# A change to a kernel

A Trainium2 kernel in raw Bass. Each change is traced through the code before it is run; then its result is given, and at the end why.

## The inputs

From the reference program:

~~~python
kernel_name = 'mk_recurrent_d1_jaxref_r8_2f2a8e'
~~~

The reference program's inputs, by name, type and shape:

~~~text
L0_attn_hidden_states: float32 [4, 256, 512]
L0_attn_W_in: float32 [2048, 512]
L0_attn_conv_w: float32 [1024, 4]
L0_attn_conv_b: float32 [1024]
L0_attn_Wx: float32 [64, 1024]
L0_attn_dt_ln_w: float32 [32]
L0_attn_b_ln_w: float32 [16]
L0_attn_c_ln_w: float32 [16]
L0_attn_Wdt: float32 [1024, 32]
L0_attn_dt_bias: float32 [1024]
L0_attn_A: float32 [1024, 16]
L0_attn_D_param: float32 [1024]
L0_attn_W_out: float32 [512, 1024]
L0_ffn_gate_w: float32 [8, 512]
L0_ffn_gate_b: float32 [8]
L0_ffn_expert_w: float32 [8, 512, 512]
L0_ffn_expert_b: float32 [8, 512]
~~~

## The kernel

This version passes the check below. Parts that the changes do not touch are left out, as marked.

~~~python
import concourse.bass as bass
from concourse import mybir
from contextlib import ExitStack
F32 = mybir.dt.float32
U32 = mybir.dt.uint32
ALU = mybir.AluOpType
ACT = mybir.ActivationFunctionType
AX = mybir.AxisListType
P = 128
BATCHES, STEPS, HID = 4, 256, 512
CHAN, STATES, TAPS, RANK = 1024, 16, 4, 32
SSM = RANK + 2 * STATES
EXPERTS = 8
TOKENS = BATCHES * STEPS
TT = TOKENS // P
TB = STEPS // P
KT = HID // P
JT = CHAN // P
UNITS = BATCHES * JT
NC = 4
CH = STATES // NC
CW = NC * STEPS
CHUNKS = UNITS * CH
GJ = 4
GW = TB * CHAN // GJ
ETILES = TT + EXPERTS - 1
SLOTS = ETILES * P
LN_EPS, RMS_EPS = 1e-5, 1e-6
PAIRS = UNITS // 2
BP = JT // 2
R_STATE, R_U, R_DELTA, R_YD = 6, 12, 4, 16
POOLED = 1
PRODUCT_AHEAD = 3
B_LOAD_AT = (27, 27, 29, 30)
C_ID, C_TRI, C_ONE = 0, P, 2 * P
C_GRP = 3 * P
C_IOTA = C_GRP + SSM
C_IOTA8 = C_IOTA + EXPERTS
C_STEP = C_IOTA8 + EXPERTS
C_TILE = C_STEP + EXPERTS
C_MASK = C_TILE + ETILES
C_ALL = C_MASK + EXPERTS * TT
V_TAP, V_CB, V_DTB, V_D, V_A = 0, TAPS, TAPS + 1, TAPS + 2, TAPS + 3
V_ALL = V_A + STATES
SUM = 2
U_AT = ((), (2, 4, 9, 20), (0, 3, 6, 19), (3, 15, 17, 18))
G_AT = ((3, 4), (6, 8, 11, 19), (1, 4, 10, 18), (4, 6, 13, 17))
X_AT = (0, 23, 22, 22)
SILU_AT = (6, 23, 21, 21)
E_AT = (13, 15, 18, 21, 25, 27, 30, 31, 34, 39, 42, 45, 48, 52, 56)
O_AT = ((60, 65, 74, 75), (84, 87, 90, 101), (107, 113, 119, 121))
GATHER_AT, SILU_ROWS_AT = (58, 79, 100), (62, 85, 105)
LAST_O_AT = (116, 125)
AFTER = dict(TA=1, UA=2, UC=2, GA=1, XA=1, EV=1, BA=1, OM=2,
             XS=1, XM=1, XR=2, XP=2, XN=3)
BEFORE = dict(D=8, DX=7, DE=6, DP=6, DW=5, DM=3)
XT_BEFORE, Y_AFTER, B_AFTER = 2, 1, 2
ROUTE_AT = (3, 3, 4, 4)
SCATTER_AT, SCATTER_EVERY = 5, 1
FIRST = ("XM", "XS", "UA", "FG", "OL", "E", "DP", "T", "XN", "G", "UC", "OM", "XR", "XP", "D", "XT", "X",
         "CH", "B", "LG", "U", "BL", "RT", "RO", "TA", "DE", "DW", "RP", "OF", "GA", "SC", "OA", "O", "DX", "SU",
         "OP", "LN", "XA", "Y", "BA", "BE", "DM", "EV", "OQ")
LAST = CHUNKS + SUM + Y_AFTER + 2
def timetable():
    at = {q: [] for q in range(-1, LAST + 1)}
    def put(q, *task):
        at[q].append(task)
    at[-1] = [("LN", 0), ("LN", 1), ("LF", 0), ("LF", 1), ("T", 0), ("T", 1), ("TA", 0), ("TA", 1),
# ... lines 69 to 74 left out
    at[0] = [("T", 2), ("TA", 2), ("T", 3), ("LG", 0), ("LG", 1), ("LF", 7), ("TA", 3), ("G", 0, 1), ("T", 4), ("TA", 4), ("GA", 0, 1), ("T", 5), ("TA", 5),
             ("LG", 2), ("T", 6), ("TA", 6), ("T", 7), ("TA", 7), ("LG", 3), ("LG", 4)]
    at[1] = [("LG", 5)]
    at[2] = [("LG", 6), ("LG", 7)]
# ... lines 79 to 100 left out
            for n in range(BP):
                put(base + SILU_AT[b], "SU", BP * b + n)
            put(base + X_AT[b], "X", b)
            for stage in ("XS", "XM", "XR", "XP", "XN"):
                put(base + X_AT[b] + AFTER[stage], stage, b)
        put(base + SILU_AT[b], "SG", b)
    for q, stage in zip(ROUTE_AT, ("CH", "RT", "RO", "RP")):
        put(q, stage)
    for n in range(TT):
        put(SCATTER_AT + n * SCATTER_EVERY // 2, "SC", n)
    for k, q in enumerate(E_AT):
        put(q - XT_BEFORE, "XT", k)
        put(q - XT_BEFORE + AFTER["XA"], "XA", k)
# ... lines 114 to 132 left out
    for tt in range(TB):
        put(LAST_O_AT[tt], "OP", tt)
    for q in range(1, LAST + 1):
        at[q].sort(key=lambda t: FIRST.index("SU" if t[0] in ("SG", "SF") else t[0]))
    return at
TIMES = timetable()
PLAN = [(q, TIMES[q]) for q in range(-1, LAST + 1)]
ORDER = [t for _, ts in PLAN for t in ts]
PE_KINDS = ("T", "U", "X", "XM", "D", "G", "RT", "XT", "E", "B", "O", "OP")
JOBS = [t for t in ORDER if t[0] in PE_KINDS]
SPARE_BANKS = {("U", 2): "wp", ("U", 3): "yp"}
WARM = (3, 1)
BANK, BEFORE_IN_BANK, _had = {}, {}, [None, None]
for _t in JOBS:
    if _t in SPARE_BANKS:
        continue
    _b = 1 - BANK[("OP", 0)] if ("OP", 0) in BANK else len(BANK) % 2
    BANK[_t], BEFORE_IN_BANK[_t], _had[_b] = _b, _had[_b], _t
def pooled(q):
    return q >= CH and q % CH == POOLED
def b_loads(b, c):
    return 16 * (b if c == 0 else b + 1)
def on_vector(chunks):
    return chunks - on_gpsimd(chunks)
def on_gpsimd(chunks):
    return sum(map(pooled, range(chunks)))
def ordinal(task):
    return [t for t in ORDER if t[0] == task[0]].index(task)
def ssm_moe_program(nc, x, w_u, w_g, chan, w_x, w_dt, norm_w, gate_b, gate_w, exp_w, exp_b, w_out, consts, out):
    xs = nc.dram_tensor("tokens_by_expert", (SLOTS, HID), F32, kind="Internal").ap()
    ys = nc.dram_tensor("expert_rows", (SLOTS, HID), F32, kind="Internal").ap()
    bc = nc.dram_tensor("bc_by_state", (BATCHES, 2 * STATES * STEPS), F32, kind="Internal").ap()
    ctx = ExitStack()
    with ctx:
        def sb(name, shape, dt=F32):
            return ctx.enter_context(nc.sbuf_tensor(name, shape, dt))
        def pb(name, shape):
            return ctx.enter_context(nc.psum_tensor(name, shape, F32))
        def sem(name):
            return ctx.enter_context(nc.semaphore(name))
        cst = sb("cst", [P, C_ALL])
        ident = cst[:, C_ID:C_ID + P]
# ... lines 175 to 187 left out
        ur = sb("ur", [P, R_U, STEPS])
        dl = sb("dl", [P, R_DELTA, STEPS])
        spx = sb("spx", [P, 2 * STEPS])
        ud = sb("ud", [P, 2, STEPS])
        wsb = sb("wsb", [P, 2 * STEPS])
        st = sb("st", [P, R_STATE, CW])
        bb = sb("bb", [P, STATES * STEPS])
        cb = sb("cb", [P, STATES * STEPS])
        gt = sb("gt", [P, 2, TB, CHAN])
        ygt = sb("ygt", [P, 2, TB, P])
        yd = sb("yd", [P, R_YD, STEPS])
        xg = sb("xg", [P, 2, HID])
        xgt = sb("xgt", [P, KT, P])
        ebr = sb("ebr", [P, 2, HID])
        yr = sb("yr", [P, HID])
        fg = sb("fg", [P, TB, HID])
        xr = sb("xr", [P, TB, HID])
        stats = sb("stats", [P, TT, 6])
        mv = sb("mv", [P, TT, 2])
        rstd = sb("rstd", [P, TT])
        half = sb("half", [P, 4])
        sq = sb("sq", [SSM, STEPS])[:, :]
        nt = sb("nt", [SSM, STEPS])
        NE = EXPERTS * TT
        at, scratch = 0, {}
# ... lines 213 to 219 left out
        ek = sb("ek", [P, ETILES], U32)
# ... lines 221 to 228 left out
        l_cst, l_ch, l_rw, l_lnw, l_wx, l_wdt, l_gw, l_wg, l_wo = (sem(n) for n in (
            "l_cst", "l_ch", "l_rw", "l_lnw", "l_wx", "l_wdt", "l_gw", "l_wg", "l_wo"))
        l_b = [sem(f"l_b{c}") for c in range(CH)]
        l_c = [sem(f"l_c{c}") for c in range(CH)]
        l_xg = [sem(f"l_xg{s}") for s in range(2)]
        l_e = [sem(f"l_e{s}") for s in range(2)]
        l_xr = [sem(f"l_xr{t}") for t in range(TB)]
        l_fg = [sem(f"l_fg{t}") for t in range(TT)]
        s_zero, s_bc, s_scat = sem("s_zero"), sem("s_bc"), sem("s_scat")
        s_ys = sem("s_ys")
        s_out = [sem(f"s_out{t}") for t in range(TB)]
        exp_done, wb_done, pb_done, scan_done, cm_done, nsum_done = (sem(n) for n in (
            "exp_done", "wb_done", "pb_done", "scan_done", "cm_done", "nsum_done"))
        filled = {n: sem(f"filled_{n}") for n in PE_KINDS + ("LG", "BL", "OQ", "OL")}
        freed = {n: sem(f"freed_{n}") for n in PE_KINDS[:-1] + ("LG", "BL")}
        cleared, zeroed, const_half = sem("cleared"), sem("zeroed"), sem("const_half")
        var_done, rstd_done, xn_done = sem("var_done"), sem("rstd_done"), sem("xn_done")
        ua_done, tap_done = sem("ua_done"), sem("tap_done")
        silu_u, silu_g, silu_f, ud_done = sem("silu_u"), sem("silu_g"), sem("silu_f"), sem("ud_done")
        sq_done, ms_done = sem("sq_done"), sem("ms_done")
        rms_log, rms_done = sem("rms_log"), sem("rms_done")
        spx_done, spe_done, spl_done = sem("spx_done"), sem("spe_done"), sem("spl_done")
# ... lines 251 to 253 left out
        delta_done, w_done, wp_done = sem("delta_done"), sem("w_done"), sem("wp_done")
# ... lines 255 to 258 left out
        def state(q):
            return st[:, q % R_STATE, :].rearrange("p (n t) -> p n t", n=NC)
        def bank(task):
            if task in SPARE_BANKS:
                return {"wp": wp, "yp": yp}[SPARE_BANKS[task]]
            return mp[BANK[task]]
        def pair(ring, p, size):
            at = 2 * p % size
            return ring[:, at:at + 2, :].rearrange("p u t -> p (u t)")
        last_pair = wp[:, 0:STEPS], dA[0][:, 0:STEPS]
        def rows_of(b, tt):
            return fg[:, tt, :] if b < 2 else gt[:, 0, b - 2, tt * HID:(tt + 1) * HID]
        @block.sync
        def _(sp):
            def x_tile(t):
                return x[t * P:(t + 1) * P, :]
# ... lines 275 to 284 left out
            def store_bc(b):
                sp.wait_ge(freed["XM"], b + 1)
                sp.dma_start(bc[b].rearrange("(s t) -> s t", t=STEPS), nt[RANK:SSM, :]).then_inc(s_bc, 16)
            def load_bc(b, c, which):
                sp.wait_ge(s_bc, 16 * (b + 1))
                last = CH * JT * b - CH + c
                if which == 0:
                    if b and c == POOLED:
                        sp.wait_ge(pb_done, on_gpsimd(last + 1))
                    elif b:
                        sp.wait_ge(wb_done, on_vector(last + 1))
                    src = bc[b, c * CW:(c + 1) * CW]
                    sp.dma_start(bb[:, c * CW:(c + 1) * CW], src.partition_broadcast(P)).then_inc(l_b[c], 16)
                else:
                    if b:
                        sp.wait_ge(cm_done, last + 1)
                    src = bc[b, (CH + c) * CW:(CH + c + 1) * CW]
                    sp.dma_start(cb[:, c * CW:(c + 1) * CW], src.partition_broadcast(P)).then_inc(l_c[c], 16)
            def load_expert_tokens(k):
                if k == 0:
                    sp.wait_ge(s_scat, 16 * TT)
                if k >= 2:
                    sp.wait_ge(filled["XT"], k - 1)
                sp.dma_start(xg[:, k % 2, :], xs[k * P:(k + 1) * P, :]).then_inc(l_xg[k % 2], 16)
            def load_expert_weights(k):
                s = k % 2
                if k == 0:
                    sp.wait_ge(s_scat, 16 * TT)
                    sp.wait_ge(freed["T"], TT)
                if k >= 2:
                    sp.wait_ge(filled["E"], k - 1)
                    sp.wait_ge(freed["E"], k - 1)
                e = sp.value_load(ek[0:1, k:k + 1], min_val=0, max_val=EXPERTS - 1)
                sp.dma_start(ew[:, s, :, :], exp_w[bass.ds(e, 1), :, :, :].rearrange("o p k h -> (o p) k h")).then_inc(l_e[s], 16)
                sp.dma_start(ebr[:, s, :], exp_b[bass.ds(e, 1), :].broadcast_to([P, HID])).then_inc(l_e[s], 16)
            def store_expert_tile(k):
                sp.wait_ge(freed["E"], k + 1)
                sp.dma_start(ys[k * P:(k + 1) * P, :], yr[:, :]).then_inc(s_ys, 16)
            def load_residual(b, tt):
                if b:
                    sp.wait_ge(s_out[tt], 16 * b)
                else:
                    sp.wait_ge(s_zero, 16)
                sp.dma_start(xr[:, tt, :], x_tile(TB * b + tt)).then_inc(l_xr[tt], 16)
# ... lines 329 to 331 left out
            for q, tasks in PLAN[1:]:
# ... lines 333 to 338 left out
                for t in tasks:
# ... lines 340 to 343 left out
                        load_residual(0, 1)
                    if t == ("SC", TT - 1):
                        sp.wait_ge(routed, 1)
                        for k in range(2):
                            load_expert_tokens(k)
                            load_expert_weights(k)
                    if t[0] == "XA" and t[1] + 2 < ETILES:
                        load_expert_tokens(t[1] + 2)
                    if t[0] == "EV":
                        store_expert_tile(t[1])
                        if t[1] + 2 < ETILES:
                            load_expert_weights(t[1] + 2)
                        if t[1] == ETILES - 1:
                            sp.wait_ge(filled["E"], ETILES)
                            sp.dma_start(wo, w_out).then_inc(l_wo, 16)
                    if t[0] == "OA":
                        _, ob, tt = t
# ... lines 361 to 369 left out
            for tt, done in ((1, tail_done), (0, out_done)):
                sp.wait_ge(done, 1 if tt else TB * (BATCHES - 1) + 1)
                row = (TB * (BATCHES - 1) + tt) * P
                sp.dma_start(out[row:row + P, :], xr[:, tt, :]).then_inc(s_out[tt], 16)
# ... lines 374 to 376 left out
        def _(pool):
            pool.memset(half[:, :], -0.5).then_inc(const_half, 1)
            pool.wait_ge(const_half, 1)
            def product(q):
                i, c = divmod(q, CH)
                pool.wait_ge(l_b[c], b_loads(i // JT, c))
                pool.wait_ge(w_done, i // 2 + 1)
                if q >= R_STATE:
                    pool.wait_ge(nsum_done, q - R_STATE + 1)
                nc.gpsimd.tensor_tensor(state(q), wsb[:, (i % 2) * STEPS:(i % 2 + 1) * STEPS].unsqueeze(1).broadcast_to([P, NC, STEPS]),
                                        bb[:, c * CW:(c + 1) * CW].rearrange("p (n t) -> p n t", n=NC),
                                        ALU.mult).then_inc(pb_done, 1)
            for q, tasks in PLAN:
                if 0 <= q < CHUNKS:
# ... lines 391 to 395 left out
                    if q == 0:
                        pool.wait_ge(zeroed, 1)
                        pool.dma_start(xs.rearrange("(k p) h -> p k h", p=P),
                                       xr[:, 0:1, :].broadcast_to([P, ETILES, HID])).then_inc(s_zero, 16)
                    if pooled(q + PRODUCT_AHEAD) and q + PRODUCT_AHEAD < CHUNKS:
                        product(q + PRODUCT_AHEAD)
                for t in tasks:
# ... lines 403 to 420 left out
                    if t[0] == "DW":
                        p = t[1]
                        if p == 0:
                            pool.wait_ge(delta_done, 1)
                            pool.wait_ge(silu_u, 1)
                            nc.gpsimd.tensor_tensor(wsb[:, STEPS:2 * STEPS], dl[:, 1, :], ur[:, 1, :], ALU.mult).then_inc(w_done, 1)
                            continue
                        pool.wait_ge(delta_done, p + 1)
                        pool.wait_ge(silu_u, p + 1)
                        if p:
                            pool.wait_ge(wp_done, p)
                            pool.wait_ge(pb_done, on_gpsimd(2 * CH * p))
                        nc.gpsimd.tensor_tensor(wsb[:, :], pair(dl, p, R_DELTA), pair(ur, p, R_U), ALU.mult).then_inc(w_done, 1)
                    if t[0] == "SC":
                        if t[1] == 0:
                            pool.wait_ge(routed, 1)
                            pool.wait_ge(s_zero, 16)
                            pool.wait_ge(xn_done, TT)
                        pool.indirect_dma_start(xs, bass.IndirectOffsetOnAxis(ap=slot[:, t[1]:t[1] + 1], axis=0),
                                                xn[:, t[1], :], None).then_inc(s_scat, 16)
                    if t[0] == "FG":
                        b = t[1]
                        if b == 0:
                            pool.wait_ge(s_ys, 16 * ETILES)
                        if b == 1:
                            pool.wait_ge(out_done, TB * b)
# ... lines 447 to 463 left out
        def _(act):
# ... lines 465 to 469 left out
            act.dma_start(gw[:, :, :], gate_w).then_inc(l_gw, 16)
            act.dma_start(rw[:, :], gate_b.broadcast_to([P, EXPERTS])).then_inc(l_rw, 16)
            nc.scalar.preload_act_table_set("silu_and_others")
            act.wait_ge(l_ch, 16)
# ... lines 474 to 489 left out
            def skip(i):
                act.wait_ge(silu_u, i // 2 + 1)
                if i >= 2:
                    act.wait_ge(nsum_done, CH * (i - 2) + 1)
                j = i % JT
                nc.scalar.activation(ud[:, i % 2, :], ur[:, i % R_U, :], ACT.Copy,
                                     scale=ch[:, j, V_D:V_D + 1]).then_inc(ud_done, 1)
            def softplus_half(h, m, abs_done, relu_done, exp_done, log_done):
                s = spx[:, h * STEPS:(h + 1) * STEPS]
                nc.scalar.activation(s, m, ACT.Abs, bias=ch[:, h, V_DTB:V_DTB + 1]).then_inc(abs_done, 1)
                nc.scalar.activation(dl[:, h, :], m, ACT.Relu, bias=ch[:, h, V_DTB:V_DTB + 1]).then_inc(relu_done, 1)
                act.wait_ge(abs_done, 1)
                nc.scalar.activation(s, s, ACT.Exp, scale=-1.0).then_inc(exp_done, 1)
                act.wait_ge(exp_done, 1)
                nc.scalar.activation(s, s, ACT.Ln, bias=1.0).then_inc(log_done, 1)
            def softplus_first_half():
                act.wait_ge(dt_half, 1)
                softplus_half(0, bank(("D", 0))[:, 0:STEPS], abs_half, relu_half, exp_half, log_half)
            def softplus_second_half():
                act.wait_ge(filled["D"], 1)
                softplus_half(1, yp[:, 0:STEPS], spx_done, freed["D"], spe_done, spl_done)
            def table(name):
                nc.scalar.preload_act_table_set(name)
            silus = ("SU", "SG", "SF")
            for q, tasks in PLAN:
                if 0 <= q < CHUNKS:
                    if q == 0:
                        exps(0)
# ... lines 518 to 524 left out
                for at, t in enumerate(tasks):
                    n = ordinal(t)
                    if t == ("DX", 0):
                        softplus_first_half()
                        continue
                    if q >= 0 and t[0] in silus and (not at or tasks[at - 1][0] not in silus):
                        table("silu_and_others")
                    job = {"TA": "T", "UA": "U", "XS": "X", "GA": "G", "XA": "XT", "BA": "B", "DX": "D"}.get(t[0])
                    if job:
                        act.wait_ge(filled[job], n + 1)
                        m = bank((job,) + t[1:])
                    if t[0] == "TA":
                        nc.scalar.activation(xnt[:, :, t[1] * P:(t[1] + 1) * P],
                                             m[:, 0:KT * P].rearrange("p (k c) -> p k c", k=KT), ACT.Copy
                                             ).then_inc(freed["T"], 1)
                    if t[0] == "UA":
                        p = t[1]
                        if p >= R_U // 2:
                            before = p - R_U // 2
                            act.wait_ge(w_done, before + 1)
                            if before == 0:
                                act.wait_ge(wp_done, 1)
                            act.wait_ge(ud_done, 2 * before + 2)
                            act.wait_ge(filled["X"], before // BP + 1)
                        for h in range(2):
                            j = (2 * p + h) % JT
                            last = nc.scalar.activation(ur[:, (2 * p + h) % R_U, :], m[:, h * STEPS:(h + 1) * STEPS],
                                                        ACT.Identity, scale=ch[:, j, TAPS - 1:TAPS],
                                                        bias=ch[:, j, V_CB:V_CB + 1])
                        last.then_inc(ua_done, 1)
                    if t[0] == "XS":
                        b = t[1]
                        if b >= 1:
                            act.wait_ge(freed["XM"], b)
                            act.wait_ge(filled["D"], BP * b)
                            act.wait_ge(s_bc, 16 * b)
                        nc.scalar.activation(sq[:, :], m[0:SSM, 0:STEPS], ACT.Square).then_inc(sq_done, 1)
                        nc.scalar.activation(nt[:, :], m[0:SSM, 0:STEPS], ACT.Copy).then_inc(freed["X"], 1)
                    if t[0] == "XP":
                        act.wait_ge(ms_done, n + 1)
                        nc.scalar.activation(sq[:, :], sq[:, :], ACT.Ln).then_inc(rms_log, 1)
                        act.wait_ge(rms_log, n + 1)
                        nc.scalar.activation(sq[:, :], sq[:, :], ACT.Exp, scale=-0.5).then_inc(rms_done, 1)
                    if t[0] == "GA":
                        _, b, g = t
# ... lines 570 to 572 left out
                        nc.scalar.activation(gt[:, b % 2, tt, col:col + GW], m[:, 0:GW],
                                             ACT.Copy).then_inc(freed["G"], 1)
                    if t[0] == "XA":
                        if n:
                            act.wait_ge(filled["E"], n)
                        nc.scalar.activation(xgt[:, :, :], m[:, 0:KT * P].rearrange("p (k c) -> p k c", k=KT),
                                             ACT.Copy).then_inc(freed["XT"], 1)
                    if t[0] == "BA":
                        p = t[1]
                        if 2 * p >= R_YD:
                            act.wait_ge(filled["O"], 2 * TB * (p // BP - 1))
                        nc.scalar.activation(pair(yd, p, R_YD), m[:, 0:2 * STEPS], ACT.Copy).then_inc(freed["B"], 1)
                    if t[0] == "BE":
                        act.wait_ge(filled["BL"], t[1] + 1)
                        nc.scalar.activation(yd[:, (UNITS - 2 + t[1]) % R_YD, :], last_pair[t[1]], ACT.Copy
                                             ).then_inc(freed["BL"], 1)
# ... lines 589 to 622 left out
                    if t[0] == "DM" and t[1]:
                        p = t[1]
                        act.wait_ge(w_done, p + 1)
                        act.wait_ge(wb_done, on_vector(2 * CH * p))
                        nc.scalar.activation(wp[:, :], wsb[:, :], ACT.Copy).then_inc(wp_done, 1)
                    if t[0] == "DE":
                        p = t[1]
                        act.wait_ge(spx_done, p + 1)
                        nc.scalar.activation(spx[:, :], spx[:, :], ACT.Exp, scale=-1.0).then_inc(spe_done, 1)
                        act.wait_ge(spe_done, p + 1)
                        nc.scalar.activation(spx[:, :], spx[:, :], ACT.Ln, bias=1.0).then_inc(spl_done, 1)
        @block.vector
        def _(dve):
            links = [0]
            def link(ins):
                links[0] += 1
                ins.then_inc(chain, 1)
                dve.wait_ge(chain, links[0])
# ... lines 641 to 644 left out
            def product(q):
                i, c = divmod(q, CH)
                if q // (CH * JT) == 0 and c == 0:
                    dve.wait_ge(b_copied, 1)
                else:
                    dve.wait_ge(l_b[c], b_loads(i // JT, c))
                if i == 0:
                    dve.wait_ge(w_half, 1)
                else:
                    dve.wait_ge(wp_done, i // 2 + 1)
                if q >= R_STATE:
                    dve.wait_ge(nsum_done, q - R_STATE + 1)
                nc.vector.tensor_tensor(state(q), wp[:, (i % 2) * STEPS:(i % 2 + 1) * STEPS].unsqueeze(1).broadcast_to([P, NC, STEPS]),
                                        bb[:, c * CW:(c + 1) * CW].rearrange("p (n t) -> p n t", n=NC),
                                        ALU.mult).then_inc(wb_done, 1)
            def scan(q):
                dve.wait_ge(exp_done, q + 1)
                if pooled(q):
                    dve.wait_ge(pb_done, on_gpsimd(q + 1))
                else:
                    dve.wait_ge(wb_done, on_vector(q + 1))
                nc.vector.tensor_tensor_scan(st[:, q % R_STATE, :], dA[q % 2][:, :], st[:, q % R_STATE, :], 0.0,
                                             ALU.mult, ALU.add).then_inc(scan_done, 1)
            def layernorm(t):
                dve.wait_ge(l_x[t], 16)
                link(nc.vector.bn_stats(stats[:, t, :], xn[:, t, :]))
                link(nc.vector.bn_aggr(mv[:, t, :], stats[:, t, :]))
                nc.vector.tensor_scalar(mv[:, t, 1:2], mv[:, t, 1:2], LN_EPS, None, ALU.add).then_inc(var_done, 1)
            def normalise(t):
                dve.wait_ge(rstd_done, t + 1)
                nc.vector.tensor_scalar(xn[:, t, :], xn[:, t, :], mv[:, t, 0:1], rstd[:, t:t + 1],
                                        ALU.subtract, ALU.mult).then_inc(xn_done, 1)
# ... lines 677 to 691 left out
                def v(a):
                    return a[:, :].rearrange("p (t e) -> p t e", e=EXPERTS)
                def by_expert(a):
                    return a.unsqueeze(1).broadcast_to([P, TT, EXPERTS])
                def by_tile(a):
                    return a.unsqueeze(2).broadcast_to([P, TT, EXPERTS])
# ... lines 698 to 708 left out
            def route(m):
                nc.vector.tensor_copy(cnt[:, :], m[:, 0:2 * NE]).then_inc(freed["RT"], 1)
                dve.wait_ge(freed["RT"], 1)
                et = "p (e t) -> p e t"
# ... lines 713 to 725 left out
            def place():
# ... lines 727 to 738 left out
                link(nc.vector.tensor_reduce(lg[:, 0:ETILES], cmp, AX.X, ALU.add))
                nc.vector.tensor_scalar(ek[:, :], lg[:, 0:ETILES], float(EXPERTS - 1), None, ALU.min).then_inc(routed, 1)
            def copy_first_b():
                dve.wait_ge(b_spread, 1)
                nc.vector.tensor_copy(bb[:, 0:CW], dA[1][:, :]).then_inc(b_copied, 1)
                dve.wait_ge(b_copied, 1)
                nc.vector.memset(dA[1][:, :].rearrange("p (n t) -> p n t", n=NC)[:, :, 0:1], 0.0).then_inc(cleared, 1)
            def first_w(unit, delta, done):
                dve.wait_ge(delta, 1)
                dve.wait_ge(silu_u, 1)
                dve.wait_ge(freed["U"], 3)
                nc.vector.tensor_tensor(wp[:, unit * STEPS:(unit + 1) * STEPS], dl[:, unit, :], ur[:, unit, :],
                                        ALU.mult).then_inc(done, 1)
            for q, tasks in PLAN:
                if 0 <= q < CHUNKS:
                    if q == 0:
                        product(0)
                    scan(q)
                    if q == 0:
                        product(1)
                        first_w(1, delta_done, wp_done)
                    if q + 2 < CHUNKS and not pooled(q + 2):
                        product(q + 2)
                for t in tasks:
                    n = ordinal(t)
                    job = {"UC": "U", "XR": "XM", "RO": "RT", "EV": "E", "OM": "O"}.get(t[0])
                    if job:
                        dve.wait_ge(filled[job], n + 1)
                        m = bank((job,) + t[1:])
                    if t[0] == "LN":
# ... lines 769 to 777 left out
                    if t[0] == "XR":
                        nc.vector.tensor_scalar(sq[:, :], m[0:SSM, 0:STEPS], RMS_EPS, None, ALU.add).then_inc(ms_done, 1)
                    if t[0] == "XN":
                        if n == 0:
# ... lines 782 to 791 left out
                        nc.vector.scalar_tensor_tensor(out=nt[:, :], in0=r, scalar=lnw[:, 0:1], in1=nt[:, :],
                                                       op0=ALU.mult, op1=ALU.mult).then_inc(freed["XM"], 1)
                    if t[0] == "CH":
                        dve.wait_ge(l_cst, 16)
                        dve.wait_ge(l_rw, 16)
                        dve.wait_ge(filled["LG"], TT)
                        choose(logits)
                    if t[0] == "RO":
# ... lines 800 to 804 left out
                    if t[0] == "Y":
                        i = t[1]
                        b, j = divmod(i, JT)
                        dve.wait_ge(nsum_done, CH * (i + 1))
                        dve.wait_ge(silu_g, b + 1)
                        if i >= 2:
                            dve.wait_ge(filled["B"], i // 2)
                        nc.vector.tensor_tensor(ygt[:, i % 2, :, :], ysum, gt[:, b % 2, :, j * P:(j + 1) * P],
                                                ALU.mult).then_inc(y_taken, 1)
                    if t[0] == "EV":
                        if n:
                            dve.wait_ge(s_ys, 16 * n)
                        nc.vector.tensor_tensor(yr[:, :], m[:, 0:HID], ebr[:, n % 2, :],
                                                ALU.add).then_inc(freed["E"], 1)
                    if t[0] == "OM":
                        _, b, tt, h = t
                        cols = slice(h * STEPS, (h + 1) * STEPS)
                        dve.wait_ge(silu_f, min(b, 2) + 1)
                        f = rows_of(b, tt)[:, cols]
                        nc.vector.tensor_tensor(f, m[:, 0:STEPS], f, ALU.mult).then_inc(freed["O"], 1)
                    if t[0] == "OF":
                        dve.wait_ge(filled["OL"], 1)
                        dve.wait_ge(silu_f, 3)
                        for tt in range(TB):
                            f = rows_of(BATCHES - 1, tt)
                            nc.vector.tensor_tensor(f, bank(("OP", tt))[:, 0:HID], f, ALU.mult).then_inc(tail_mul, 1)
                        dve.wait_ge(tail_mul, TB)
                        dve.wait_ge(l_xr[1], 16 * BATCHES)
                        nc.vector.tensor_tensor(xr[:, 1, :], xr[:, 1, :], f, ALU.add).then_inc(tail_done, 1)
        @block.tensor
        def _(pe):
            def mm(o, l, r, start, stop):
                return nc.tensor.matmul(o, l, r, start=start, stop=stop, skip_group_check=True)
            def flip(o, src, start=True, stop=True):
                return nc.tensor.matmul(o, src, ident, is_transpose=True, start=start, stop=stop, skip_group_check=True)
            def sum_states(q):
# ... lines 841 to 850 left out
                for n in range(NC):
                    for tt in range(TB):
                        at = n * STEPS + tt * P
                        last = flip(ysum[:, tt, :], st[:, q % R_STATE, at:at + P], start=False,
                                    stop=(c == CH - 1 and n == NC - 1))
                last.then_inc(nsum_done, 1)
            def warm(count):
                for _ in range(count):
                    mm(yp[:, 0:2 * P], ident, cst[:, 0:2 * P], True, True)
            pe.wait_ge(l_cst, 16)
            warm(WARM[0])
            for q, tasks in PLAN:
# ... lines 863 to 865 left out
                for t in tasks:
# ... lines 867 to 900 left out
                    if t[0] == "X":
                        b = t[1]
                        if n == 0:
                            pe.wait_ge(l_wx, 16)
                        for j in range(JT):
                            if j % 2 == 0:
                                pe.wait_ge(silu_u, BP * b + j // 2 + 1)
                            last = mm(m[0:SSM, 0:STEPS], wx[:, j, :], ur[:, (JT * b + j) % R_U, :], j == 0, j == JT - 1)
                    if t[0] == "XM":
                        pe.wait_ge(sq_done, n + 1)
                        last = mm(m[0:SSM, 0:STEPS], cst[0:SSM, C_GRP:C_GRP + SSM], sq[:, :], True, True)
                    if t[0] == "D":
                        p = t[1]
                        b = p // BP
                        if n == 0:
                            pe.wait_ge(l_wdt, 16)
                        pe.wait_ge(freed["XM"], b + 1)
                        for h in range(2):
                            j = (2 * p + h) % JT
                            if p == 0 and h:
                                last.then_inc(dt_half, 1)
                                pe.wait_ge(freed["U"], BP)
                                m = yp[:, :]
                            o = m[:, 0:STEPS] if p == 0 else m[:, h * STEPS:(h + 1) * STEPS]
# ... lines 925 to 947 left out
                    if t[0] == "XT":
                        pe.wait_ge(l_xg[n % 2], 16 * (n // 2 + 1))
                        for k in range(KT):
                            last = flip(m[:, k * P:(k + 1) * P], xg[:, n % 2, k * P:(k + 1) * P])
                    if t[0] == "E":
                        pe.wait_ge(freed["XT"], n + 1)
                        pe.wait_ge(l_e[n % 2], 32 * (n // 2 + 1))
                        for k in range(KT):
                            last = mm(m[:, 0:HID], xgt[:, k, :], ew[:, n % 2, k, :], k == 0, k == KT - 1)
                    if t[0] == "B":
                        p = t[1]
                        pe.wait_ge(y_taken, 2 * p + 2)
                        for h in range(2):
# ... lines 961 to 963 left out
                    if t[0] == "O":
                        _, b, tt, h = t
                        if n == 0:
                            pe.wait_ge(l_wo, 16)
                        pe.wait_ge(freed["B"], BP * (b + 1))
                        for j in range(JT):
                            last = mm(m[:, 0:STEPS], yd[:, (JT * b + j) % R_YD, tt * P:(tt + 1) * P],
                                      wo[:, j, h * STEPS:(h + 1) * STEPS], j == 0, j == JT - 1)
                    if t[0] == "BL":
                        h = t[1]
                        pe.wait_ge(y_taken, UNITS - 1 + h)
                        if h == 0:
                            pe.wait_ge(wb_done, on_vector(CHUNKS))
                        else:
                            pe.wait_ge(scan_done, CHUNKS - 1)
                        for tt in range(TB):
                            last = flip(last_pair[h][:, tt * P:(tt + 1) * P], ygt[:, h, tt, :])
                    if t[0] in ("OP", "OQ", "OL"):
# ... lines 982 to 990 left out
                        for tt, tiles in parts:
                            for j in tiles:
                                last = mm(bank(("OP", tt))[:, 0:HID],
                                          yd[:, (JT * (BATCHES - 1) + j) % R_YD, tt * P:(tt + 1) * P],
                                          wo[:, j, :], j == 0, j == JT - 1)
                    last.then_inc(filled[t[0]], 1)
                if sum_last and 0 <= q - SUM < CHUNKS:
                    sum_states(q - SUM)
# ... lines 999 to 1012 left out
def kernel(**inputs):
# ... lines 1014 to 1017 left out
    def tiled(a, tiles):
        return a.reshape(tiles, P, -1).transpose(1, 0, 2)
# ... lines 1020 to 1039 left out
    args = [nc.dram_tensor(k, v.shape, mybir.dt.from_np(v.dtype), kind="ExternalInput").ap() for k, v in arrays.items()]
    out = nc.dram_tensor("out", (TOKENS, HID), F32, kind="ExternalOutput").ap()
# ... lines 1042 to 1045 left out
~~~

## The check

Each version is built for the chip and then run in the instruction-level simulator with its race detector on. The run must end, and the outputs must be finite and agree with the reference within bounds. A version can fail by a data race, a semaphore race, a deadlock, NaN or inf, wrong values, a read of memory that it has not written, or a refusal by the build. The simulator fills memory that was never written with NaN and refuses most reads of bytes that still belong to an earlier tile. The race detector takes semaphore waits and drains, with what follows from them, as order. Queue order serves between TensorE's matmuls and transposes, except in the row-tile case below; on another engine it does not order a compute instruction's write after an earlier compute instruction's read, whatever the distance. It also counts as data races, when nothing orders them, two engines on one PSUM bank and 32-partition quadrant, reads included; two matmuls from different row tiles of one tiling mode into one bank and quadrant; and two Pool instructions in which different Q7 cores both read or both write the same 16 partitions, the cores being counted from each operand's start partition. A wait on an engine's compute instruction covers its earlier compute instructions. Most reads of SBUF or PSUM bytes last written under another tensor's name are refused, padding included.

## Change 1, to the kernel above

~~~diff
--- before.py
+++ after.py
@@ -30,6 +30,7 @@
 BP = JT // 2
 R_STATE, R_U, R_DELTA, R_YD = 6, 12, 4, 16
 POOLED = 1
+CROSSED, CROSSED_BATCHES, CROSS_AHEAD = CH - 1, (2, 3), 3
 PRODUCT_AHEAD = 3
 B_LOAD_AT = (27, 27, 29, 30)
 C_ID, C_TRI, C_ONE = 0, P, 2 * P
@@ -57,9 +58,9 @@
 XT_BEFORE, Y_AFTER, B_AFTER = 2, 1, 2
 ROUTE_AT = (3, 3, 4, 4)
 SCATTER_AT, SCATTER_EVERY = 5, 1
-FIRST = ("XM", "XS", "UA", "FG", "OL", "E", "DP", "T", "XN", "G", "UC", "OM", "XR", "XP", "D", "XT", "X",
+FIRST = ("XM", "XS", "UA", "PA", "BC", "WA", "FG", "OL", "E", "DP", "T", "XN", "G", "UC", "OM", "XR", "XP", "D", "XT", "X",
          "CH", "B", "LG", "U", "BL", "RT", "RO", "TA", "DE", "DW", "RP", "OF", "GA", "SC", "OA", "O", "DX", "SU",
-         "OP", "LN", "XA", "Y", "BA", "BE", "DM", "EV", "OQ")
+         "WT", "PB", "BT", "BD", "OP", "LN", "XA", "Y", "BA", "BE", "DM", "EV", "OQ")
 LAST = CHUNKS + SUM + Y_AFTER + 2
 def timetable():
     at = {q: [] for q in range(-1, LAST + 1)}
@@ -104,6 +105,17 @@
             for stage in ("XS", "XM", "XR", "XP", "XN"):
                 put(base + X_AT[b] + AFTER[stage], stage, b)
         put(base + SILU_AT[b], "SG", b)
+    for b in CROSSED_BATCHES:
+        put(CH * JT * (b - 1) + X_AT[b] + AFTER["XN"] + 1, "BT", b)
+        put(CH * JT * (b - 1) + X_AT[b] + AFTER["XN"] + 2, "BC", b)
+        put(CH * JT * b - 1, "BD", b)
+        for p in range(BP * b, BP * (b + 1)):
+            put(2 * CH * p - 3, "WT", p)
+            put(2 * CH * p - 2, "WA", p)
+        for i in range(JT * b, JT * (b + 1)):
+            for h in range(2):
+                put(CH * i + CROSSED - CROSS_AHEAD, "PB", i, h)
+                put(CH * i + CROSSED - CROSS_AHEAD + 1, "PA", i, h)
     for q, stage in zip(ROUTE_AT, ("CH", "RT", "RO", "RP")):
         put(q, stage)
     for n in range(TT):
@@ -138,7 +150,7 @@
 TIMES = timetable()
 PLAN = [(q, TIMES[q]) for q in range(-1, LAST + 1)]
 ORDER = [t for _, ts in PLAN for t in ts]
-PE_KINDS = ("T", "U", "X", "XM", "D", "G", "RT", "XT", "E", "B", "O", "OP")
+PE_KINDS = ("T", "U", "X", "XM", "D", "G", "RT", "XT", "E", "B", "O", "BT", "WT", "PB", "OP")
 JOBS = [t for t in ORDER if t[0] in PE_KINDS]
 SPARE_BANKS = {("U", 2): "wp", ("U", 3): "yp"}
 WARM = (3, 1)
@@ -150,10 +162,14 @@
     BANK[_t], BEFORE_IN_BANK[_t], _had[_b] = _b, _had[_b], _t
 def pooled(q):
     return q >= CH and q % CH == POOLED
+def crossed(q):
+    return q // (CH * JT) in CROSSED_BATCHES and q % CH == CROSSED
+def on_tensor(chunks):
+    return sum(map(crossed, range(chunks)))
 def b_loads(b, c):
     return 16 * (b if c == 0 else b + 1)
 def on_vector(chunks):
-    return chunks - on_gpsimd(chunks)
+    return chunks - on_gpsimd(chunks) - on_tensor(chunks)
 def on_gpsimd(chunks):
     return sum(map(pooled, range(chunks)))
 def ordinal(task):
@@ -191,14 +207,17 @@
         ud = sb("ud", [P, 2, STEPS])
         wsb = sb("wsb", [P, 2 * STEPS])
         st = sb("st", [P, R_STATE, CW])
+        wt = sb("wt", [P, 2, TB, P])
+        bt = sb("bt", [P, TB, NC])
         bb = sb("bb", [P, STATES * STEPS])
+        diag = bb[:, CROSSED * CW:(CROSSED + 1) * CW].rearrange("p (t n c) -> p t n c", t=TB, n=NC)
         cb = sb("cb", [P, STATES * STEPS])
         gt = sb("gt", [P, 2, TB, CHAN])
         ygt = sb("ygt", [P, 2, TB, P])
         yd = sb("yd", [P, R_YD, STEPS])
         xg = sb("xg", [P, 2, HID])
         xgt = sb("xgt", [P, KT, P])
-        ebr = sb("ebr", [P, 2, HID])
+        ebr = sb("ebr", [P, HID])
         yr = sb("yr", [P, HID])
         fg = sb("fg", [P, TB, HID])
         xr = sb("xr", [P, TB, HID])
@@ -232,6 +251,7 @@
         l_c = [sem(f"l_c{c}") for c in range(CH)]
         l_xg = [sem(f"l_xg{s}") for s in range(2)]
         l_e = [sem(f"l_e{s}") for s in range(2)]
+        l_eb = sem("l_eb")
         l_xr = [sem(f"l_xr{t}") for t in range(TB)]
         l_fg = [sem(f"l_fg{t}") for t in range(TT)]
         s_zero, s_bc, s_scat = sem("s_zero"), sem("s_bc"), sem("s_scat")
@@ -241,6 +261,7 @@
             "exp_done", "wb_done", "pb_done", "scan_done", "cm_done", "nsum_done"))
         filled = {n: sem(f"filled_{n}") for n in PE_KINDS + ("LG", "BL", "OQ", "OL")}
         freed = {n: sem(f"freed_{n}") for n in PE_KINDS[:-1] + ("LG", "BL")}
+        diag_done = sem("diag_done")
         cleared, zeroed, const_half = sem("cleared"), sem("zeroed"), sem("const_half")
         var_done, rstd_done, xn_done = sem("var_done"), sem("rstd_done"), sem("xn_done")
         ua_done, tap_done = sem("ua_done"), sem("tap_done")
@@ -289,6 +310,8 @@
                 sp.wait_ge(s_bc, 16 * (b + 1))
                 last = CH * JT * b - CH + c
                 if which == 0:
+                    if c == CROSSED and b in CROSSED_BATCHES:
+                        return
                     if b and c == POOLED:
                         sp.wait_ge(pb_done, on_gpsimd(last + 1))
                     elif b:
@@ -316,7 +339,11 @@
                     sp.wait_ge(freed["E"], k - 1)
                 e = sp.value_load(ek[0:1, k:k + 1], min_val=0, max_val=EXPERTS - 1)
                 sp.dma_start(ew[:, s, :, :], exp_w[bass.ds(e, 1), :, :, :].rearrange("o p k h -> (o p) k h")).then_inc(l_e[s], 16)
-                sp.dma_start(ebr[:, s, :], exp_b[bass.ds(e, 1), :].broadcast_to([P, HID])).then_inc(l_e[s], 16)
+            def load_expert_bias(k):
+                if k:
+                    sp.wait_ge(freed["E"], k)
+                e = sp.value_load(ek[0:1, k:k + 1], min_val=0, max_val=EXPERTS - 1)
+                sp.dma_start(ebr[:, :], exp_b[bass.ds(e, 1), :].broadcast_to([P, HID])).then_inc(l_eb, 16)
             def store_expert_tile(k):
                 sp.wait_ge(freed["E"], k + 1)
                 sp.dma_start(ys[k * P:(k + 1) * P, :], yr[:, :]).then_inc(s_ys, 16)
@@ -347,10 +374,14 @@
                         for k in range(2):
                             load_expert_tokens(k)
                             load_expert_weights(k)
+                            if k == 0:
+                                load_expert_bias(0)
                     if t[0] == "XA" and t[1] + 2 < ETILES:
                         load_expert_tokens(t[1] + 2)
                     if t[0] == "EV":
                         store_expert_tile(t[1])
+                        if t[1] + 1 < ETILES:
+                            load_expert_bias(t[1] + 1)
                         if t[1] + 2 < ETILES:
                             load_expert_weights(t[1] + 2)
                         if t[1] == ETILES - 1:
@@ -430,6 +461,8 @@
                         if p:
                             pool.wait_ge(wp_done, p)
                             pool.wait_ge(pb_done, on_gpsimd(2 * CH * p))
+                        if (p - 1) // BP in CROSSED_BATCHES:
+                            pool.wait_ge(filled["WT"], p - BP * CROSSED_BATCHES[0])
                         nc.gpsimd.tensor_tensor(wsb[:, :], pair(dl, p, R_DELTA), pair(ur, p, R_U), ALU.mult).then_inc(w_done, 1)
                     if t[0] == "SC":
                         if t[1] == 0:
@@ -508,6 +541,16 @@
             def softplus_second_half():
                 act.wait_ge(filled["D"], 1)
                 softplus_half(1, yp[:, 0:STEPS], spx_done, freed["D"], spe_done, spl_done)
+            def diagonals(b):
+                act.wait_ge(freed["BT"], CROSSED_BATCHES.index(b) + 1)
+                if b == CROSSED_BATCHES[0]:
+                    act.wait_ge(wb_done, on_vector(CH * JT * b))
+                else:
+                    act.wait_ge(filled["PB"], 2 * on_tensor(CH * JT * b))
+                for tt in range(TB):
+                    for n in range(NC):
+                        last = nc.scalar.activation(diag[:, tt, n, :], ident, ACT.Copy, scale=bt[:, tt, n:n + 1])
+                last.then_inc(diag_done, 1)
             def table(name):
                 nc.scalar.preload_act_table_set(name)
             silus = ("SU", "SG", "SF")
@@ -529,7 +572,9 @@
                         continue
                     if q >= 0 and t[0] in silus and (not at or tasks[at - 1][0] not in silus):
                         table("silu_and_others")
-                    job = {"TA": "T", "UA": "U", "XS": "X", "GA": "G", "XA": "XT", "BA": "B", "DX": "D"}.get(t[0])
+                    if t[0] == "BD":
+                        diagonals(t[1])
+                    job = {"BC": "BT", "WA": "WT", "PA": "PB", "TA": "T", "UA": "U", "XS": "X", "GA": "G", "XA": "XT", "BA": "B", "DX": "D"}.get(t[0])
                     if job:
                         act.wait_ge(filled[job], n + 1)
                         m = bank((job,) + t[1:])
@@ -552,12 +597,27 @@
                                                         ACT.Identity, scale=ch[:, j, TAPS - 1:TAPS],
                                                         bias=ch[:, j, V_CB:V_CB + 1])
                         last.then_inc(ua_done, 1)
+                    if t[0] == "BC":
+                        at = RANK + CROSSED * NC
+                        nc.scalar.activation(bt[:, :, :], m[:, 0:TB * SSM].rearrange("p (t s) -> p t s", t=TB)[:, :, at:at + NC],
+                                             ACT.Copy).then_inc(freed["BT"], 1)
+                    if t[0] == "WA":
+                        act.wait_ge(filled["PB"], 2 * on_tensor(2 * CH * t[1]))
+                        nc.scalar.activation(wt[:, :, :, :].rearrange("p u t c -> p (u t c)"), m[:, :],
+                                             ACT.Copy).then_inc(freed["WT"], 1)
+                    if t[0] == "PA":
+                        q, h = CH * t[1] + CROSSED, t[2]
+                        act.wait_ge(nsum_done, q - R_STATE + 1)
+                        nc.scalar.activation(st[:, q % R_STATE, h * 2 * STEPS:(h + 1) * 2 * STEPS], m[:, :],
+                                             ACT.Copy).then_inc(freed["PB"], 1)
                     if t[0] == "XS":
                         b = t[1]
                         if b >= 1:
                             act.wait_ge(freed["XM"], b)
                             act.wait_ge(filled["D"], BP * b)
                             act.wait_ge(s_bc, 16 * b)
+                            if b - 1 in CROSSED_BATCHES:
+                                act.wait_ge(filled["BT"], CROSSED_BATCHES.index(b - 1) + 1)
                         nc.scalar.activation(sq[:, :], m[0:SSM, 0:STEPS], ACT.Square).then_inc(sq_done, 1)
                         nc.scalar.activation(nt[:, :], m[0:SSM, 0:STEPS], ACT.Copy).then_inc(freed["X"], 1)
                     if t[0] == "XP":
@@ -659,7 +719,9 @@
                                         ALU.mult).then_inc(wb_done, 1)
             def scan(q):
                 dve.wait_ge(exp_done, q + 1)
-                if pooled(q):
+                if crossed(q):
+                    dve.wait_ge(freed["PB"], 2 * on_tensor(q + 1))
+                elif pooled(q):
                     dve.wait_ge(pb_done, on_gpsimd(q + 1))
                 else:
                     dve.wait_ge(wb_done, on_vector(q + 1))
@@ -757,7 +819,7 @@
                     if q == 0:
                         product(1)
                         first_w(1, delta_done, wp_done)
-                    if q + 2 < CHUNKS and not pooled(q + 2):
+                    if q + 2 < CHUNKS and not pooled(q + 2) and not crossed(q + 2):
                         product(q + 2)
                 for t in tasks:
                     n = ordinal(t)
@@ -814,7 +876,8 @@
                     if t[0] == "EV":
                         if n:
                             dve.wait_ge(s_ys, 16 * n)
-                        nc.vector.tensor_tensor(yr[:, :], m[:, 0:HID], ebr[:, n % 2, :],
+                        dve.wait_ge(l_eb, 16 * (n + 1))
+                        nc.vector.tensor_tensor(yr[:, :], m[:, 0:HID], ebr[:, :],
                                                 ALU.add).then_inc(freed["E"], 1)
                     if t[0] == "OM":
                         _, b, tt, h = t
@@ -906,6 +969,24 @@
                             if j % 2 == 0:
                                 pe.wait_ge(silu_u, BP * b + j // 2 + 1)
                             last = mm(m[0:SSM, 0:STEPS], wx[:, j, :], ur[:, (JT * b + j) % R_U, :], j == 0, j == JT - 1)
+                    if t[0] == "BT":
+                        pe.wait_ge(freed["XM"], t[1] + 1)
+                        for tt in range(TB):
+                            last = nc.tensor.matmul(m[:, tt * SSM:(tt + 1) * SSM], nt[:, tt * P:(tt + 1) * P], ident[0:SSM, 0:SSM],
+                                                    is_transpose=True, start=True, stop=True, skip_group_check=True)
+                    if t[0] == "WT":
+                        pe.wait_ge(w_done, t[1] + 1)
+                        for u in range(2):
+                            for tt in range(TB):
+                                at = u * STEPS + tt * P
+                                last = flip(m[:, (TB * u + tt) * P:(TB * u + tt + 1) * P], wsb[:, at:at + P])
+                    if t[0] == "PB":
+                        _, i, h = t
+                        pe.wait_ge(diag_done, CROSSED_BATCHES.index(i // JT) + 1)
+                        pe.wait_ge(freed["WT"], i // 2 - BP * CROSSED_BATCHES[0] + 1)
+                        o = m.rearrange("p (n t) -> p n t", n=2)
+                        for tt in range(TB):
+                            last = mm(o[:, :, tt * P:(tt + 1) * P], wt[:, i % 2, tt, :], diag[:, tt, 2 * h:2 * h + 2, :], True, True)
                     if t[0] == "XM":
                         pe.wait_ge(sq_done, n + 1)
                         last = mm(m[0:SSM, 0:STEPS], cst[0:SSM, C_GRP:C_GRP + SSM], sq[:, :], True, True)
@@ -951,7 +1032,7 @@
                             last = flip(m[:, k * P:(k + 1) * P], xg[:, n % 2, k * P:(k + 1) * P])
                     if t[0] == "E":
                         pe.wait_ge(freed["XT"], n + 1)
-                        pe.wait_ge(l_e[n % 2], 32 * (n // 2 + 1))
+                        pe.wait_ge(l_e[n % 2], 16 * (n // 2 + 1))
                         for k in range(KT):
                             last = mm(m[:, 0:HID], xgt[:, k, :], ew[:, n % 2, k, :], k == 0, k == KT - 1)
                     if t[0] == "B":
~~~

### Trace

1. The hunks in order.
- Constants: `CROSSED`=3, batches (2,3), `CROSS_AHEAD`=3.
- `FIRST`: PA, BC and WA go near the front; WT, PB, BT and BD go late.
- `timetable`: puts BT, BC, BD, WT, WA, PB and PA.
- `PE_KINDS`: BT, WT and PB join the two-bank rotation, with `filled` and `freed` semaphores.
- Counters: `crossed`, `on_tensor`, `on_vector`.
- Buffers: new `wt`, `bt`; `diag` is a view of `bb` columns 3072..4095; `ebr` is halved.
- Semaphores: `l_eb`, `diag_done`.
- Sync: skips the B load of chunk 3 in batches 2 and 3; the expert bias load is split off.
- Pool: DW waits on `filled["WT"]`.
- ACT: `diagonals`, BC, WA, PA, and a wait in XS.
- DVE: `scan` waits on `freed["PB"]`, no product for crossed chunks, EV waits on `l_eb`.
- PE: BT, WT, PB; `l_e` threshold 32 becomes 16.

2. Arithmetic of the new product. CH=4, JT=8, BP=4, 128 chunks. BC takes columns 32+12=44..47 of each transposed block, which are the B rows of states 12..15, as chunk 3 requires. `diag[:, tt, n, :]` is the identity scaled per partition by B at time 128*tt+p. PB computes `wt.T @ diag`, so output [channel, (n, c)] is w[channel, c]*B[n, c]. The two halves h fill columns 0..511 and 512..1023 of the state. The layout matches `product`, and 512 fp32 columns fit one bank. Each `start=True` clears bits only, not the other half's data. The values are right.

3. Is `diag` written over live B data? For b=2, `wb_done >= on_vector(64)` covers product 63, the last reader. For b=3, `filled["PB"] >= 16` covers PB(23,1). Is `bt` rewritten by BC(3) while `diagonals(2)` still reads it? PB(16,0) on PE waited on `diag_done >= 1`, BT(3) follows it on PE, and BC waits on `filled["BT"] >= 2`. That path is ordered.

4. Are `wsb` and `wt` reused safely? DW(9) waits on `filled["WT"] >= 1`, DW(13) on 5, and WTs exist for p=8..15, so the counts match. WA(9) waits on `filled["PB"] >= 2*on_tensor(72)`=4, which is PB(17,1). PB(18) waits on `freed["WT"] >= 2`. Both agree.

5. State slot and scan. PA for unit 16 writes chunk 67 after `nsum_done >= 62`, so chunk 61 (same slot) has been summed. `scan(67)` waits on `freed["PB"] >= 2`. For unit 31 it is chunk 127 with `nsum_done >= 122`, and the scan needs 32. These close.

6. Expert bias. `load_expert_bias(k)` waits on `freed["E"] >= k` before overwriting the single row buffer, and EV n waits on `l_eb >= 16*(n+1)`. Only one bias load is in flight. `l_e[s]` now gets 16 per use, matching the new threshold. No fault here.

7. The bank rotation. `_b = ... len(BANK) % 2` alternates jobs between two banks, and `BEFORE_IN_BANK` names the job whose release is needed first. The PE lines that wait on it are left out (867-900), but that table exists for this, and reusing a bank without such a wait would race. PB(i,0) and PB(i,1) are consecutive jobs at q=4i, so they occupy both banks. PA(i,0) and PA(i,1) run on ACT at q=4i+1. Which job precedes them in the banks, and who releases it?

8. Take q=64. `BEFORE = dict(D=8, DX=7, DE=6, ... DM=3)`. The new WT at `2*CH*p - 3` matches DM=3, so these offsets count back from 8p. The puts themselves are in left-out lines. D(9) then falls at 72-8=64, and DX(9) at 65. In `FIRST`, D precedes PB, so PE runs D(9), then PB(16,0), PB(16,1). If D(9) has bank x, PB(16,0) has 1-x and PB(16,1) has x. A further job between them would only shift the dependence to PB(16,0), directly or by a chain. One of the two PB jobs therefore needs `freed["D"]` for D(9).

9. Who gives that release? ACT's job map has `"DX": "D"`, and DX is the stage that reads the D bank on ACT. At q=65 ACT's list is sorted by `FIRST`, where "PA" is fourth and "DX" comes long after. ACT thus issues PA(16,0), then PA(16,1) with `act.wait_ge(filled["PB"], 2)`, and only afterwards DX(9). PE is inside PB(16,1), waiting for D(9) to be freed. ACT is at PA(16,1), waiting for PB(16,1) to be filled. DX(9) stands behind that wait in the same instruction stream. The Trainium skill's big-picture page says each engine has its own instruction stream and meets the others only through semaphores, and the PSUM page calls ScalarE's queue strict FIFO. Nothing can pull DX ahead, so the cycle closes.

10. Does it depend on one inferred time? A second instance: `G_AT[3]` starts with 4. With base `CH*JT*(b-1)`=64, the same base the new BT line uses with `X_AT`, G(3,0) falls at 68 and GA at 69. PB(17,0) and PB(17,1) are also at 68 and PA(17,*) at 69. G precedes PB on PE, while GA comes after PA on ACT. The pattern is identical. The base is plausible: Y of unit 15, the last reader of that `gt` slot, lands near q=66. D also recurs at 8p-8 for later p, always a multiple of 4 and always beside a PB pair.

11. Could an earlier failure come first? Before q=64 BT(2), WT(8) and BD(2) have run. BT(2) at 58 takes one bank and BC follows at 59. WT(8) at 61 takes one bank and WA(8) follows at 62. Operands there look legal: 64-row transpose against `ident[0:64, 0:64]`, and ACT reading PSUM. `m.rearrange` on the bank object rests on the left-out `mp` declaration. The SBUF total is left out too: `wt` adds 2 KiB per partition, `bt` 32 bytes, and `ebr` gives back 2 KiB.

12. Weighing. Data flow, counts and values hold; the fault is the order of evacuation. ACT waits for both PB halves before releasing the bank job that PE needs to issue the second half. This happens on every schedule at about q=64. What remains uncertain is the left-out timetable placement of D and G. The forecast is a deadlock.

Verdict before the run: it deadlocks (chance of passing: 12 in 100).

### Result

The version deadlocked.

~~~text
DeadlockException: Deadlock detected!
simulate(): machine quiescent with 6 timeline(s) still parked — deadlock:
  Core 0: PE waits for ACT, ACT waits for PE.
  Core 0: PE is stuck at I-5527 (EventSemaphore, just before kernel.py:900): freed_D (Sem183) is 9 and must be >= 10. ACT I-2255 (Activation, kernel.py:678) would add 1, but comes 7 instructions after I-2246, where ACT is stuck; 6 more instructions would add to it.
  Core 0: ACT is stuck at I-2246 (EventSemaphore, just before kernel.py:611): filled_PB (Sem173) is 1 and must be >= 2. PE I-5529 (Matmult, kernel.py:900) would add 1, but comes 2 instructions after I-5527, where PE is stuck; 30 more instructions would add to it.
  Core 0: SP is stuck at I-664 (DMACopy, kernel.py:394): out_done (Sem230) is 0 and must be >= 1. PL I-1128 (TensorTensor, kernel.py:491) would add 1, but comes 9 instructions after I-1113, where PL is stuck; 6 more instructions would add to it.
  Core 0: PL is stuck at I-1113 (TensorTensor, kernel.py:417): nsum_done (Sem159) is 63 and must be >= 64. PE I-5538 (Matmult, kernel.py:902) would add 1, but comes 10 instructions after I-5527, where PE is stuck; 64 more instructions would add to it.
  Core 0: DVE is stuck at I-3773 (EventSemaphore, just before kernel.py:874): nsum_done (Sem159) is 63 and must be >= 64. PE I-5538 (Matmult, kernel.py:902) would add 1, but comes 10 instructions after I-5527, where PE is stuck; 64 more instructions would add to it.
~~~

## Trying a fix

Step 9 found it; step 10 names the `G` twin. PE lacks `freed_D` 10, the release of `D(9)`; ACT, short of `filled_PB` 2, stands at `PA(16,1)` ahead of it. `PA` must follow `GA`, `DX` and, likely at q=68, `BA`.

~~~diff
--- before.py
+++ after.py
@@ -59,7 +59,7 @@
 ROUTE_AT = (3, 3, 4, 4)
 SCATTER_AT, SCATTER_EVERY = 5, 1
-FIRST = ("XM", "XS", "UA", "PA", "BC", "WA", "FG", "OL", "E", "DP", "T", "XN", "G", "UC", "OM", "XR", "XP", "D", "XT", "X",
+FIRST = ("XM", "XS", "UA", "BC", "WA", "FG", "OL", "E", "DP", "T", "XN", "G", "UC", "OM", "XR", "XP", "D", "XT", "X",
          "CH", "B", "LG", "U", "BL", "RT", "RO", "TA", "DE", "DW", "RP", "OF", "GA", "SC", "OA", "O", "DX", "SU",
-         "WT", "PB", "BT", "BD", "OP", "LN", "XA", "Y", "BA", "BE", "DM", "EV", "OQ")
+         "WT", "PB", "BT", "BD", "OP", "LN", "XA", "Y", "BA", "PA", "BE", "DM", "EV", "OQ")
 LAST = CHUNKS + SUM + Y_AFTER + 2
 def timetable():
~~~

ACT now empties `G`, `D` and `B` banks before it waits for `PB`, matching PE's order, also where `OP` leaves one rotating bank. No count or buffer changes. `PA` now stands behind the SiLU tasks, whose inputs likely come from earlier times, so no new cycle is expected. Left-out placements, and races in the last two batches, which the stop at q=64 kept from running, remain the risk; a pass is likelier than not. Chance of passing: 77 in 100.

The patched version deadlocked.

~~~text
DeadlockException: Deadlock detected!
simulate(): machine quiescent with 6 timeline(s) still parked — deadlock:
  Core 0: ACT waits for PE, PE waits for DVE, DVE waits for ACT.
  Core 0: ACT is stuck at I-2503 (EventSemaphore, just before kernel.py:611): filled_PB (Sem173) is 11 and must be >= 12. PE I-5921 (Matmult, kernel.py:900) would add 1, but comes 2 instructions after I-5919, where PE is stuck; 20 more instructions would add to it.
  Core 0: PE is stuck at I-5919 (EventSemaphore, just before kernel.py:900): freed_O (Sem189) is 4 and must be >= 5. DVE I-3950 (TensorTensor, kernel.py:887) would add 1, but comes 3 instructions after I-3946, where DVE is stuck; 7 more instructions would add to it.
[cut]
~~~

### A second try, on top of the first

The first fault is gone: ACT passed q=65, and a second fault now shows. ACT needs `filled_PB` 12, `PB(21,1)`; PE needs `freed_O` 5, the release of `O(1,0,0)`, both jobs timed at q=84. `AFTER` gives `OM=2`, so DVE releases `O` at q=86. DVE's own line is cut; likely it stands at `product(88)`, which comes first and needs `wp_done` 12. `DM(11)` gives that on ACT at 8*11-3=85, but `FIRST` sorts `DM` behind `PA(21,1)`. The change set this off by listing `PB` after `O`. As long as `DM(11)` stands behind `PA(21,1)`, `PB(21,1)` must not need `O`'s bank, released at q+2. Listing it before `O` supplies that, so its second half no longer waits for DVE's q=86. Moving `DM` ahead of `PA` would leave that wait. Other printed `O` times before a `PB` release by q+1.

~~~diff
--- before.py
+++ after.py
@@ -60,6 +60,6 @@
 SCATTER_AT, SCATTER_EVERY = 5, 1
 FIRST = ("XM", "XS", "UA", "BC", "WA", "FG", "OL", "E", "DP", "T", "XN", "G", "UC", "OM", "XR", "XP", "D", "XT", "X",
-         "CH", "B", "LG", "U", "BL", "RT", "RO", "TA", "DE", "DW", "RP", "OF", "GA", "SC", "OA", "O", "DX", "SU",
-         "WT", "PB", "BT", "BD", "OP", "LN", "XA", "Y", "BA", "PA", "BE", "DM", "EV", "OQ")
+         "CH", "B", "LG", "U", "BL", "RT", "RO", "TA", "DE", "DW", "RP", "OF", "GA", "SC", "OA", "PB", "O", "DX", "SU",
+         "WT", "BT", "BD", "OP", "LN", "XA", "Y", "BA", "PA", "BE", "DM", "EV", "OQ")
 LAST = CHUNKS + SUM + Y_AFTER + 2
 def timetable():
~~~

At q=84 the two `PB` halves now need only the `U` banks, released by `UC` at 83 and 84. `PA(21,1)` can finish, `DM(11)` follows, then `product(88)` and `OM`. `O` waits for `PA(21,0)`, which precedes it without a cycle. `PB` still follows `G`, `D` and `B`, as `PA` follows their releases. No written count or buffer size changes. Left-out placements and the untested chunks past q=86 keep the risk real, though a pass is likelier. Chance of passing: 73 in 100.

The patched version passed the check.

The run confirms both orders in `FIRST` together; it ran in the simulator, not on a chip. The patch cures the fault and keeps `PB` on TensorE. With it, `O` at q=84 waits for `PA(21,0)`, and `PA` follows ACT's SiLU tasks. The q=84 slot and the `U` banks rest on left-out lines. If a `B` falls at q=68, as the first try takes as likely, then `B(9)` falls at q=84, two pairs of eight chunks later. `PB(21,1)` then waits for `BA(9)`, which ACT runs before `PA(21,1)`, and not for a `U` bank. `PA` behind `BA` alone is the first try, which deadlocked; `PB` before `O` was not run without it. "WA" still precedes "GA" and "DX".

## Why change 1 failed

The rule comes from the code: in a two-bank rotation, each TensorE job waits until its bank's previous holder is released. An in-order engine must therefore not wait for a later job of a bank before it gives the release which that job needs. Before the change, the rotation held no `PB`, so no `PA` wait stood ahead of "DX".

The second fault runs the same rule through a third engine. `O` is released by DVE, `OM=2` slots later, behind DVE's own product. That product likely needed a `DM` which ACT held behind `PA`. So a job must also not need a release whose engine waits, however indirectly, for a task behind the wait for that job.

A chip would hang too: each engine runs its own stream, ScalarE's queue is strict FIFO, and the debugging page lists unsatisfiable waits as a hang cause.

The trace in hindsight. The cause was right, and steps 8 and 9 decided it.

The placement of D and DX rested on left-out `timetable` lines, and the bank wait on left-out PE lines. The first message bears out the order of D and DX around the PB and PA tasks, though not their slot numbers. It also confirms the bank wait and that PB(16,1) is the blocked half.

Step 10's G(3,0) at 68 rests on a left-out base and was not run against the old order. The patched version moves PA behind GA, so it does not have that pattern. The trace looked at banks that ACT releases and did not reach `O`, whose release on DVE closed the second cycle. Step 7's two banks for each `PB` pair hold only until `OP(0)` takes one bank at q=116; after that `PB(30,0)` and `PB(30,1)`, and likewise unit 31's pair, use the one bank left. Step 11's space doubt is settled, since the kernel was built and simulated.

To carry over. When new jobs join a rotation of shared buffers, here two PSUM banks, list which release each job needs, and check that no evacuating engine's sorted order puts a wait for the later job ahead of that release, directly or through another engine.
